# A change to a kernel

A Trainium2 kernel in raw Bass. Each change is traced through the code before it is run; then its result is given, and at the end why.

## The inputs

The reference program's inputs, by name, type and shape:

~~~text
L0_attn_hidden_states: float32 [1, 1024, 256]
L0_attn_in_proj_w: float32 [1024, 256]
L0_attn_conv_w: float32 [512, 1, 4]
L0_attn_conv_b: float32 [512]
L0_attn_x_proj_w: float32 [160, 512]
L0_attn_dt_proj_w: float32 [512, 128]
L0_attn_dt_proj_b: float32 [512]
L0_attn_A_log: float32 [512, 16]
L0_attn_D: float32 [512]
L0_attn_out_proj_w: float32 [256, 512]
L0_ffn_weight: float32 [256, 256]
L0_ffn_gate_w: float32 [8, 256]
L0_ffn_A_w: float32 [8, 16, 256]
L0_ffn_B_w: float32 [8, 256, 16]
L0_c: float32 [1, 256]
L0_wmod: float32 [256, 1536]
L1_attn_norm1_w: float32 [256]
L1_attn_wq: float32 [256, 128]
L1_attn_wk: float32 [256, 128]
L1_attn_wv: float32 [256, 256]
L1_attn_w_ig: float32 [256, 8]
L1_attn_b_ig: float32 [8]
L1_attn_w_fg: float32 [256, 8]
L1_attn_b_fg: float32 [8]
L1_attn_w_og: float32 [256, 256]
L1_attn_mh_w: float32 [256]
L1_attn_w_out: float32 [256, 256]
L1_attn_norm2_w: float32 [256]
L1_attn_w_gate: float32 [256, 1024]
L1_attn_w_up: float32 [256, 1024]
L1_attn_w_down: float32 [1024, 256]
L1_ffn_gate_w: float32 [16, 256]
L1_ffn_w1: bfloat16 [16, 176, 256]
L1_ffn_w2: bfloat16 [16, 256, 176]
L1_ffn_w3: bfloat16 [16, 176, 256]
L1_ffn_sw1: bfloat16 [352, 256]
L1_ffn_sw2: bfloat16 [256, 352]
L1_ffn_sw3: bfloat16 [352, 256]
L1_c: float32 [1, 256]
L1_wmod: float32 [256, 1536]
~~~

## The kernel

This version passes the check below. Parts that the changes do not touch are left out, as marked.

~~~python
from contextlib import ExitStack
import concourse.bass as bass
from concourse import mybir
P = 128
T = 1024
D = 256
KC = D // P
TC = T // P
HT = 512
NH = T // HT
HC = HT // P
E = 512
EC = E // P
NS = 16
TAPS = 4
R0 = 128
E0, RL = 8, 16
H, DV = 8, 32
QR = 32
HG = 2
VE = DV + 1
FF = 1024
FC = FF // P
E1 = 16
IC = 25
RC = 22
SC = IC - RC
QD = 32
WS = 64.0
LN_EPS, RMS_EPS = 1e-5, 1e-6
CAP = 15.0
ALU = mybir.AluOpType
ACT = mybir.ActivationFunctionType
AX_X = mybir.AxisListType.X
# ... lines 35 to 37 left out
def adaln_two_layers(nc, d, out):
    ctx = ExitStack()
    with ctx:
        def sem(name):
            return ctx.enter_context(nc.semaphore(name))
        def sbt(stack, name, shape, dt=F32):
            return stack.enter_context(nc.sbuf_tensor(name, shape, dt))
# ... lines 45 to 64 left out
        small0 = sbt(ctx, "small0", [P, EC, TAPS + 3])
# ... lines 66 to 87 left out
        wx = wmix[:, sizes[0]:sizes[0] + sizes[1]].rearrange("p (j r) -> p j r", j=EC)
        wdt = wmix[:, sizes[0] + sizes[1]:]
        wmod1 = wmix[:, 0:KC * 6 * D].rearrange("p (k n) -> p k n", k=KC)
        hc = sbt(mixer, "hc", [P, EC, T])
        gate = sbt(mixer, "gate", [P, EC, T])
        dt_ = sbt(mixer, "dt_", [P, EC, T])
# ... lines 94 to 165 left out
            dwh = sbt(moe, "dwh", [P, T], BF16)
            dwr = sbt(moe, "dwr", [P, T])
            sa_ = sbt(moe, "sa_", [P, 2, HT])
            gh1 = sbt(moe, "gh1", [P, 2, HT])
            g16 = sbt(moe, "g16", [P, 2, 2, HT], F16)
            xo = sbt(moe, "xo", [P, 2, D])
        layer1.close()
        ps = ctx.enter_context(nc.psum_tensor("ps", [P, 8, HT], F32))
        def banks(b, n, rows=P):
            return ps[0:rows, b:b + n, :].rearrange("p b f -> p (b f)")
        def over(ap, shape):
            return ap.broadcast_to(shape)
        ho_head = ks[:].rearrange("p c h n -> p (c h) n")
        ho_tok = ks[:].rearrange("p c h n -> p c (h n)")
        sq_tok = qT[:].rearrange("p g t -> p (g t)").rearrange("p (a n) -> p a n", n=DV)
        names = """ld_c ld_mod0 ld_mod ln_stat ld_x0 ld_x1 ld_const ld_win ld_mix ld_ffn0 ld_attn ld_gateup ld_moe
            ld_down c_silu c_wide mod_mm mod_col gate_raw tap0_done ld_mod1 zeroed ones_ready mod_raw sp_sub ln_var ln_sd ln_norm
            ln_T ln_h in_mm in_evac conv_done hc_ready x_mm dtr_ready bc_parts dt_mm sp_exp dt_ready u_rest u_ready
            aneg_ready bc_bcast bc_copied dA_ready dbu_done scan_done cmul_dve sum_done y_evac
            out_mm f0_mm soft_arg soft_exp f0_t f0_T f0_tT f0_lora sq_ready ss_mm rms_sd w_scaled v_sb o_sb rinv_ready
            g_scaled gu_used qbd_act qbd_dve qbd_pool q_mm k_mm q_sb k_sb v_mm z_in z_tanh z_exp z_ln lif_ready
            lif_T sp_rest sp_ln relu_done sp_w z_w v_ones rows_zero sg_ready enm_ready y_gated_a y_gated_b
            var_ready dwx_zero moe_prod row_parts row_tok tok_T rr_mm w_arg w_exp kT_T ks_ready state_mm
            state_done qg_mm qw_arg qw_exp qw_ready sbd_ready s_mm g_mm arg_ready arg_masked e_ready pr_ready
            intra_mm num_ready den_ready num_sq var_sd ho_ready ho_T hoT_ready wo_mm x1_ready sq2_ready ss2_mm
            rms2_sd gu_mm sil_ready gg_ready down_mm h_hi h_split z1_mm z1_exp dw_ready dw_T dw_parts up_mm
            moe_sil g_ready ghi_ready glo_ready acc_mm x_out stored act_step dve_step""".split()
        s = {n: sem(n) for n in names}
        block = ctx.enter_context(nc.Block())
        @block.sync
        def _(sp):
            def load(dst, name, signal):
                sp.dma_start(dst, d[name]).then_inc(s[signal], 16)
            xv = d["x"].rearrange("(c p) f -> p c f", p=P)
            sp.dma_start(x[:, 0:HC, :], xv[:, 0:HC, :]).then_inc(s["ld_x0"], 16)
            sp.dma_start(x[:, HC:TC, :], xv[:, HC:TC, :]).then_inc(s["ld_x1"], 16)
            load(ident[:], "ident", "ld_const")
            load(sel[:], "sel", "ld_const")
            load(rev[:], "rev", "ld_const")
            load(small1[:], "norm_w", "ld_const")
            load(win, "win", "ld_win")
            load(small0[:], "small0", "ld_mix")
            load(alog[:], "alog", "ld_mix")
            load(wx, "wx", "ld_mix")
            load(wdt, "wdt", "ld_mix")
            sp.dma_start(wmod0[:, :, 2 * D:], d["wmod"][0][:, :, 2 * D:]).then_inc(s["ld_mod"], 16)
            load(wo0[:], "wo0", "ld_ffn0")
            load(wf0[:], "wf0", "ld_ffn0")
            load(wlb[:], "wlb", "ld_ffn0")
            sp.wait_ge(s["in_mm"], 2 * EC)
            sp.dma_start(wmod1, d["wmod"][1]).then_inc(s["ld_mod1"], 16)
            sp.wait_ge(s["out_mm"], TC)
# ... lines 218 to 234 left out
        def _(pe):
            mm = nc.tensor.matmul
            def clear(b):
                return mm(ps[:, b, :], zero16[:, 0:P], zero16[:, :], start=True, stop=False)
            wmods = (wmod0, wmod1)
            def mod_columns(l, parts, b):
                for n in parts:
                    for f in range(KC):
                        for k in range(KC):
                            lo = (0, 1, 3, 4)[n] * D + f * P
                            last = mm(ps[:, b, n * KC + f:n * KC + f + 1], wmods[l][:, k, lo:lo + P],
                                      scs[:, l, k:k + 1], start=k == 0, stop=k == KC - 1)
                return last
            def mod_gates(l, b):
                for k in range(KC):
                    gates = wmods[l][:, k, :].rearrange("p (a b f) -> p a b f", a=2, b=3)[:, :, 2, :]
                    last = mm(ps[:, b, :], scb[:, l, k, :], gates, start=k == 0, stop=k == KC - 1)
                return last
            pe.wait_ge(s["ld_mod0"], 16)
            pe.wait_ge(s["c_silu"], 1)
            mod_columns(0, (0, 1), 7).then_inc(s["mod_mm"], 1)
            def ln_transposes(n, base):
                for th in range(NH):
                    pe.wait_ge(s["ln_norm"], TC * n + HC * (th + 1))
                    for k in range(KC):
                        for c in range(HC):
                            last = nc.tensor.transpose(ps[:, base + 2 * k + th, c * P:(c + 1) * P],
                                                       xn[:, th * HC + c, k * P:(k + 1) * P], ident[:])
                    last.then_inc(s["ln_T"], 1)
            pe.wait_ge(s["ld_const"], 64)
            pe.wait_ge(s["ones_ready"], 4)
            ln_transposes(0, 0)
            pe.wait_ge(s["ln_h"], 4)
            pe.wait_ge(s["ld_win"], 16)
            pe.wait_ge(s["mod_col"], 1)
            def in_proj(g, b):
                for th in range(NH):
                    for k in range(KC):
                        last = mm(ps[:, b + th, :], win[:, k, g * P:(g + 1) * P], hT[:, k, th * HT:(th + 1) * HT],
                                  start=k == 0, stop=k == KC - 1)
                last.then_inc(s["in_mm"], 1)
            for g, b in enumerate((4, 6, 0, 2)):
                in_proj(g, b)
            pe.wait_ge(s["in_evac"], EC)
            pe.wait_ge(s["ld_mix"], 64)
            for j in range(EC):
                pe.wait_ge(s["hc_ready"], j + 1)
                for th in range(NH):
                    rhs = hc[:, j, th * HT:(th + 1) * HT]
                    mm(ps[:, th, :], wx[:, j, 0:R0], rhs, start=j == 0, stop=j == EC - 1)
                    last = mm(ps[0:3 * QD, 2 + th, :], wx[:, j, R0:R0 + 3 * QD], rhs, start=j == 0, stop=j == EC - 1)
            last.then_inc(s["x_mm"], 1)
            pe.wait_ge(s["dtr_ready"], 1)
            for j, b in enumerate((4, 6, 0, 2)):
                if b == 2:
                    pe.wait_ge(s["bc_parts"], 1)
                for th in range(NH):
                    last = mm(ps[:, b + th, :], wdt[:, j * P:(j + 1) * P], dtr[:, th * HT:(th + 1) * HT],
                              start=True, stop=True)
                last.then_inc(s["dt_mm"], 1)
            pe.wait_ge(s["ld_mod"], 16)
            pe.wait_ge(s["relu_done"], 1)
            mod_columns(0, (2, 3), 4)
            pe.wait_ge(s["c_wide"], 1)
            mod_gates(0, 5).then_inc(s["mod_mm"], 1)
            for g, b in enumerate((6, 0, 2, 4)):
                if b == 4:
                    pe.wait_ge(s["gate_raw"], 1)
                else:
                    pe.wait_ge(s["relu_done"], g + 2)
                in_proj(EC + g, b)
            pe.wait_ge(s["bc_parts"], 1)
            pe.wait_ge(s["in_evac"], 2 * EC)
            for th in range(NH):
                def bcast(n, r, h):
                    toks = bcp[:, h * HT:(h + 1) * HT]
                    mm(ps[:, 4 + r % 2, :], sel[:, n, :], toks, start=True, stop=True)
                    mm(ps[:, 6 + r % 2, :], sel[:, n + NS, :], toks, start=True, stop=True)\
                        .then_inc(s["bc_bcast"], 1)
                def group(i, last_group):
                    for r in range(4):
                        n = 4 * i + r
                        it = NS * th + n
                        if not (last_group and th == NH - 1):
                            pe.wait_ge(s["bc_copied"], it + 3)
                            if last_group:
                                bcast(r, r, th + 1)
                            else:
                                bcast(n + 4, r, th)
                        pe.wait_ge(s["cmul_dve"], it + 1)
                        for j in range(EC):
                            last = mm(ps[:, j, :], ident[:], dA[:, r, j, :], start=False, stop=last_group and r == 3)
                        last.then_inc(s["sum_done"], 1)
                if th == 0:
                    for n in range(4):
                        if n >= 2:
                            pe.wait_ge(s["bc_copied"], n - 1)
                        bcast(n, n, 0)
                else:
                    pe.wait_ge(s["y_evac"], th)
                for j in range(EC):
# ... lines 336 to 340 left out
            for c in range(TC):
                if c == 0:
                    pe.wait_ge(s["y_gated_a"], 1)
                if c == HC:
                    pe.wait_ge(s["y_gated_b"], 1)
                for j in range(EC):
                    last = mm(ps[:, (4 + c) % 8, 0:D], hc[:, j, c * P:(c + 1) * P], wo0[:, j, :],
                              start=j == 0, stop=j == EC - 1)
                last.then_inc(s["out_mm"], 1)
# ... lines 350 to 376 left out
            def values_and_gates(c):
                b = 2 * (c % 3)
                if c >= 3:
                    pe.wait_ge(s["v_sb"], c - 2)
                    pe.wait_ge(s["o_sb"], c - 2)
                for k in range(KC):
                    mm(ps[:, b, 0:D + 2 * H], hT[:, k, c * P:(c + 1) * P], wvif[:, k, :], start=k == 0, stop=k == KC - 1)
                for k in range(KC):
                    last = mm(ps[:, b + 1, 0:D], hT[:, k, c * P:(c + 1) * P], wog[:, k, :], start=k == 0, stop=k == KC - 1)
                last.then_inc(s["v_mm"], 1)
            def project(w, g, b):
                for th in range(NH):
                    for k in range(KC):
                        last = mm(ps[:, b + th, :], w[:, k, g * P:(g + 1) * P],
                                  hT[:, k, th * HT:(th + 1) * HT], start=k == 0, stop=k == KC - 1)
                return last
            pe.wait_ge(s["gate_raw"], 2)
            for c in range(3):
                values_and_gates(c)
# ... lines 396 to 411 left out
            for a in range(2):
                for t in range(TC):
                    last = nc.tensor.transpose(ps[0:3 * QD, 4 * (1 - a) + t // HC, (t % HC) * P:(t % HC + 1) * P],
                                               lif[:, a, t, :], ident[:])
            last.then_inc(s["lif_T"], 1)
            project(wq, 1, 6).then_inc(s["q_mm"], 1)
            pe.wait_ge(s["row_tok"], 1)
# ... lines 419 to 456 left out
            def g_rows(c):
                if c:
                    pe.wait_ge(s["arg_ready"], c)
                for h in range(H):
                    last = mm(ps[:, 4 + h // 4, (h % 4) * P:(h % 4 + 1) * P], sel[:, h, :], gp[:, c * P:(c + 1) * P],
                              start=True, stop=True)
                last.then_inc(s["g_mm"], 1)
            def scores(c):
                if c >= 2:
                    pe.wait_ge(s["pr_ready"], c - 1)
                for g in range(HG):
                    last = mm(ps[:, 2 * (c % 2) + g, :], kT[:, g, c * P:(c + 1) * P],
                              qbd[:, g, c].rearrange("p r t -> p (r t)"), start=True, stop=True)
                last.then_inc(s["s_mm"], 1)
# ... lines 471 to 538 left out
            def down_first(c):
                clear(c)
                for k in range(KC):
                    mm(ps[:, c, k * P:(k + 1) * P], x1T[:, k, c * P:(c + 1) * P], ident[:], start=False, stop=False)
                for f in range(FC - 1):
                    mm(ps[:, c, 0:D], gg[:, f, c * P:(c + 1) * P], wd[:, f, :], start=False, stop=False)
            def down_last(c):
                mm(ps[:, c, 0:D], gg[:, FC - 1, c * P:(c + 1) * P], wd[:, FC - 1, :], start=False, stop=True)\
                    .then_inc(s["down_mm"], 1)
# ... lines 548 to 564 left out
            def up(ic, r, th, shared):
                half = slice(th * HT, (th + 1) * HT)
                for w, b in ((w1, 2), (w3, 4)):
                    for k in range(KC):
                        for part in range(2):
                            last = mm(ps[:, b + r, :], w[:, k, bass.ts(ic, P)], h16[:, part, k, half],
                                      start=(k == 0 and part == 0), stop=(k == KC - 1 and part == 1))
                if not shared:
                    last = mm(ps[:, 6 + r, :], selx[:, ic, :], dwp[:, half], start=True, stop=True)
                last.then_inc(s["up_mm"], 1)
            def down(m, ic, r, last_one):
                pe.wait_ge(s["glo_ready"], m + 1)
                for c in range(HC):
                    for part in range(2):
                        last = mm(ps[:, c // 2, (c % 2) * D:(c % 2 + 1) * D], g16[:, r, part, c * P:(c + 1) * P],
                                  w2[:, ic, :], start=False, stop=last_one and c % 2 == 1 and part == 1)
                last.then_inc(s["acc_mm"], 1)
# ... lines 582 to 618 left out
        def _(act):
            A = nc.scalar.activation
            step = [0]
            def then(ins):
                step[0] += 1
                ins.then_inc(s["act_step"], 1)
                act.wait_ge(s["act_step"], step[0])
            act.dma_start(cs[:], d["c"]).then_inc(s["ld_c"], 16)
            act.dma_start(wmod0[:, :, 0:2 * D], d["wmod"][0][:, :, 0:2 * D]).then_inc(s["ld_mod0"], 16)
            act.wait_ge(s["ld_c"], 16)
            A(scs[:], cs[:], ACT.Silu).then_inc(s["c_silu"], 1)
            def layernorm(n, layer, shift, scale, base):
                for th in range(NH):
                    chunks = slice(th * HC, (th + 1) * HC)
                    act.wait_ge(s["ln_var"], NH * n + th + 1)
                    A(sd[:, chunks], mv[:, chunks, 1], ACT.Sqrt, bias=eps[:, 1:2]).then_inc(s["ln_sd"], 1)
                for th in range(NH):
                    act.wait_ge(s["ln_T"], NH * n + th + 1)
                    if n in (0, 2):
                        act.wait_ge(s["mod_col"], 1 + n // 2)
                    for k in range(KC):
                        A(hT[:, k, th * HT:(th + 1) * HT], ps[:, base + 2 * k + th, :], ACT.Identity,
                          bias=modc[:, layer, shift, k:k + 1], scale=modc[:, layer, scale, k:k + 1])\
                            .then_inc(s["ln_h"], 1)
            act.wait_ge(s["ones_ready"], 4)
            layernorm(0, 0, 0, 1, 0)
            act.wait_ge(s["zeroed"], 3)
            act.wait_ge(s["ld_mix"], 64)
            def hc_silu(j):
                act.wait_ge(s["conv_done"], j + 1)
                A(hc[:, j, :], cv[:, j, :], ACT.Silu).then_inc(s["hc_ready"], 1)
            for g, b in enumerate((4, 6, 0, 2)):
                act.wait_ge(s["in_mm"], g + 1)
                A(hpad[:, g, TAPS - 1:], banks(b, 2), ACT.Copy).then_inc(s["in_evac"], 1)
                act.wait_ge(s["in_evac"], g + 1)
                A(cv[:, g, :], hpad[:, g, 0:T], ACT.Identity, scale=small0[:, g, 0:1], bias=small0[:, g, 4:5])\
                    .then_inc(s["tap0_done"], 1)
                if g:
                    hc_silu(g - 1)
            hc_silu(EC - 1)
            act.wait_ge(s["ld_mix"], 64)
            then(A(alog[:], alog[:], ACT.Exp))
            nc.scalar.mul(aneg[:], alog[:], -1.0).then_inc(s["aneg_ready"], 1)
            act.wait_ge(s["x_mm"], 1)
            A(dtr[:], banks(0, 2), ACT.Copy).then_inc(s["dtr_ready"], 1)
            for j, b in enumerate((4, 6, 0, 2)):
                act.wait_ge(s["dt_mm"], j + 1)
                A(cv[:, j, :], banks(b, 2), ACT.Abs, bias=small0[:, j, 5:6])
                A(dt_[:, j, :], banks(b, 2), ACT.Relu, bias=small0[:, j, 5:6]).then_inc(s["relu_done"], 1)
            act.wait_ge(s["relu_done"], EC)
            for j in range(EC):
                A(cv[:, j, :], cv[:, j, :], ACT.Exp, scale=-1.0).then_inc(s["sp_exp"], 1)
                act.wait_ge(s["sp_exp"], j + 1)
                A(hpad[:, j, 0:T], cv[:, j, :], ACT.Identity, bias=ones[:, 0:1]).then_inc(s["sp_w"], 1)
            for j in range(EC):
                act.wait_ge(s["sp_rest"], j + 1)
                A(hpad[:, j, 0:T], hpad[:, j, 0:T], ACT.Ln).then_inc(s["sp_ln"], 1)
            for g, b in enumerate((6, 0, 2, 4)):
                act.wait_ge(s["in_mm"], EC + g + 1)
                A(gate[:, g, :], banks(b, 2), ACT.Silu).then_inc(s["in_evac"], 1)
            act.wait_ge(s["dt_ready"], EC)
            act.wait_ge(s["aneg_ready"], 1)
            for th in range(NH):
                half = slice(th * HT, (th + 1) * HT)
                def copy_bc(it, r, first):
                    act.wait_ge(s["bc_bcast"], it + 1)
                    if not first:
                        act.wait_ge(s["cmul_dve"], it - 3)
                    A(bsb[:, r % 4, :], ps[:, 4 + r % 2, :], ACT.Copy)
                    A(csb[:, r % 4, :], ps[:, 6 + r % 2, :], ACT.Copy).then_inc(s["bc_copied"], 1)
                def group(i, first, last_group):
                    for r in range(4):
                        it = NS * th + 4 * i + r
                        if not first:
                            act.wait_ge(s["sum_done"], it - 3)
                        for j in range(EC):
                            last = A(dA[:, r, j, :], dt_[:, j, half], ACT.Exp, scale=aneg[:, 4 * i + r, j:j + 1])
                        last.then_inc(s["dA_ready"], 1)
                        if not (last_group and r >= 2 and th == NH - 1):
                            copy_bc(it + 2, r + 2, first and r < 2)
                if th == 0:
                    for n in range(2):
                        copy_bc(n, n, True)
                    group(0, True, False)
                with act.Fori(1 if th == 0 else 0, NS // 4 - 1) as i:
                    group(i, False, False)
                group(NS // 4 - 1, False, True)
# ... lines 706 to 708 left out
            act.wait_ge(s["f0_T"], 1)
            A(ffn0_tT, banks(0, 2), ACT.Copy).then_inc(s["f0_tT"], 1)
            layernorm(2, 1, 0, 1, 4)
            act.wait_ge(s["ln_h"], 12)
            for k in range(KC):
                A(sq[:, k, :], hT[:, k, :], ACT.Square).then_inc(s["sq_ready"], 1)
            act.wait_ge(s["ss_mm"], 1)
            A(rinv[:, 0], ps[:, 6, 0:TC], ACT.Sqrt, scale=1.0 / D, bias=eps[:, 0:1]).then_inc(s["rms_sd"], 1)
            act.wait_ge(s["rinv_ready"], 1)
            for c in range(TC):
# ... lines 719 to 723 left out
            A(lw[:, 0], zt[:, :, H:2 * H], ACT.Exp, scale=-CAP).then_inc(s["z_exp"], 1)
            act.wait_ge(s["z_w"], 1)
            A(lw[:, 2], lw[:, 1], ACT.Ln).then_inc(s["z_ln"], 1)
            for g in range(HG):
                act.wait_ge(s["q_mm"], g + 1)
                nc.scalar.mul(qT[:, g, :], banks((2, 6)[g], 2), 0.25).then_inc(s["q_sb"], 1)
            act.wait_ge(s["tok_T"], 1)
            A(agt[:, 2].rearrange("p c h -> p (c h)"), ps[:, 2, 2 * TC * H:3 * TC * H], ACT.Exp, scale=-1.0)\
                .then_inc(s["enm_ready"], 1)
            act.wait_ge(s["q_sb"], HG)
            act.wait_ge(s["v_ones"], 3)
            for g, r in ((0, 2), (0, 3), (1, 2), (1, 3)):
                rows = slice(QD * r, QD * (r + 1))
# ... lines 737 to 744 left out
            def head_squares(th):
                heads = slice(th * HC * H, (th + 1) * HC * H)
                act.wait_ge(s["den_ready"], th + 1)
                A(sq_tok[:, heads], ho_head[:, heads], ACT.Square).then_inc(s["num_sq"], 1)
            def sums_out(c):
                act.wait_ge(s["intra_mm"], c + 1)
                A(num[:, c].rearrange("p h v -> p (h v)"), ps[:, 6 + c % 2, 0:H * VE], ACT.Copy).then_inc(s["num_ready"], 1)
# ... lines 752 to 760 left out
            def head_root(th):
                heads = slice(th * HC, (th + 1) * HC)
                act.wait_ge(s["var_ready"], th + 1)
                A(nden[:, 2, heads], nden[:, 1, heads], ACT.Sqrt, scale=1.0 / DV, bias=eps[:, 0:1]).then_inc(s["var_sd"], 1)
            def hoT_out(th):
                act.wait_ge(s["ho_T"], th + 1)
                for k in range(KC):
                    A(hoT[:, k, th * HT:(th + 1) * HT], ps[:, 2 * k + th, :], ACT.Copy).then_inc(s["hoT_ready"], 1)
# ... lines 769 to 778 left out
            act.wait_ge(s["ss2_mm"], 1)
            A(sd2[:, 0, :], banks(4, 2), ACT.Sqrt, scale=1.0 / D, bias=eps[:, 0:1]).then_inc(s["rms2_sd"], 1)
            for f in range(FC):
                act.wait_ge(s["g_scaled"], f + 1)
                A(sil[:, f % 2, :], sil[:, f % 2, :], ACT.Silu).then_inc(s["sil_ready"], 1)
            layernorm(3, 1, 2, 3, 0)
            act.wait_ge(s["z1_mm"], 1)
            A(ga_[:].rearrange("p c e -> p (c e)"), ps[:, 0, 0:TC * E1], ACT.Exp, scale=-1.0).then_inc(s["z1_exp"], 1)
            for th in range(NH):
                def silu(ic, r, first):
                    m = IC * th + ic
                    act.wait_ge(s["up_mm"], m + 1)
                    if not first:
                        act.wait_ge(s["g_ready"], m - 1)
                    A(sa_[:, r, :], ps[:, 2 + r, :], ACT.Silu).then_inc(s["moe_sil"], 1)
                if th == 0:
                    silu(0, 0, True)
                    silu(1, 1, True)
                with act.Fori(1 if th == 0 else 0, IC // 2) as i:
                    for j in range(2):
                        silu(2 * i + j, (th + j) % 2, False)
                silu(IC - 1, th, False)
        @block.gpsimd
        def _(pool):
            tt = nc.gpsimd.tensor_tensor
            nc.gpsimd.memset(ones[:], 1.0).then_inc(s["ones_ready"], 1)
            nc.gpsimd.memset(zero16[:], 0.0).then_inc(s["ones_ready"], 1)
            nc.gpsimd.memset(eps[:, 0:1], RMS_EPS).then_inc(s["ones_ready"], 1)
            nc.gpsimd.memset(eps[:, 1:2], LN_EPS).then_inc(s["ones_ready"], 1)
            nc.gpsimd.memset(hpad[:, :, 0:TAPS - 1], 0.0).then_inc(s["zeroed"], 1)
            pool.wait_ge(s["zeroed"], 1)
            nc.gpsimd.memset(bcp[3 * QD:P, :], 0.0).then_inc(s["zeroed"], 1)
            pool.wait_ge(s["zeroed"], 2)
            nc.gpsimd.memset(carry[:], 0.0).then_inc(s["zeroed"], 1)
            pool.wait_ge(s["zeroed"], 3)
            for j in range(2):
                pool.wait_ge(s["dt_ready"], j + 1)
                tt(u[:, j, :], dt_[:, j, :], hc[:, j, :], ALU.mult).then_inc(s["u_ready"], 1)
            pool.wait_ge(s["dt_ready"], EC)
            pool.wait_ge(s["u_ready"], 2)
            pool.wait_ge(s["u_rest"], 2)
            def dbu(it, r, th, first):
                pool.wait_ge(s["bc_copied"], it + 1)
                if not first:
                    pool.wait_ge(s["cmul_dve"], it - 3)
                tt(pb[:, r], u[:, :, th * HT:(th + 1) * HT], over(bsb[:, r, :].unsqueeze(1), [P, EC, HT]), ALU.mult)\
                    .then_inc(s["dbu_done"], 1)
            for r in range(4):
                dbu(r, r, 0, True)
            with pool.Fori(1, NS // 4) as i:
                for r in range(4):
                    dbu(4 * i + r, r, 0, False)
            with pool.Fori(0, NS // 4) as i:
                for r in range(4):
                    dbu(4 * i + r + NS, r, 1, False)
            pool.wait_ge(s["y_evac"], 1)
            tt(hc[:, :, 0:HT], hc[:, :, 0:HT], gate[:, :, 0:HT], ALU.mult).then_inc(s["y_gated_a"], 1)
            pool.wait_ge(s["out_mm"], TC)
            nc.gpsimd.memset(vext[:, :, :, DV:VE], 1.0).then_inc(s["v_ones"], 1)
            pool.wait_ge(s["v_ones"], 1)
            nc.gpsimd.memset(gp[3 * QD:P, :], 0.0).then_inc(s["v_ones"], 1)
            pool.wait_ge(s["v_ones"], 2)
            nc.gpsimd.memset(qbd[:], 0.0).then_inc(s["v_ones"], 1)
            pool.wait_ge(s["v_ones"], 3)
            nc.gpsimd.memset(sbd[:], 0.0).then_inc(s["v_ones"], 1)
            pool.wait_ge(s["v_ones"], 4)
            nc.gpsimd.memset(lif[:], 0.0).then_inc(s["rows_zero"], 1)
            pool.wait_ge(s["rows_zero"], 1)
            nc.gpsimd.memset(rowM[0:3 * QD, :], 0.0).then_inc(s["rows_zero"], 1)
            pool.wait_ge(s["rows_zero"], 2)
            pool.wait_ge(s["ld_attn"], 7 * 16)
            for k in range(KC):
# ... lines 851 to 865 left out
            pool.wait_ge(s["ld_attn"], 7 * 16)
            tt(sg[:], sg[:], over(mhw[:].unsqueeze(1), [P, TC, D]), ALU.mult).then_inc(s["sg_ready"], 1)
            for c in range(TC):
                pool.wait_ge(s["arg_ready"], c + 1)
# ... lines 870 to 878 left out
            for th in range(NH):
                def low_part(ic, r):
                    m = IC * th + ic
                    pool.wait_ge(s["ghi_ready"], m + 1)
                    tt(g16[:, r, 1, :], gh1[:, r, :], g16[:, r, 0, :], ALU.subtract).then_inc(s["glo_ready"], 1)
                with pool.Fori(0, IC // 2) as i:
                    for j in range(2):
# ... lines 886 to 888 left out
        def _(dve):
            V = nc.vector
            step = [0]
            def then(ins):
                step[0] += 1
                ins.then_inc(s["dve_step"], 1)
                dve.wait_ge(s["dve_step"], step[0])
            dve.wait_ge(s["c_silu"], 1)
            V.tensor_copy(scb[:], over(scs[:].unsqueeze(3), [P, 2, KC, P])).then_inc(s["c_wide"], 1)
            def ln_stats(n, th):
                if n == 0:
                    dve.wait_ge(s[f"ld_x{th}"], 16)
                for c in range(th * HC, (th + 1) * HC):
                    V.bn_stats(st[:, c, :], x[:, c, :]).then_inc(s["ln_stat"], 1)
                for c in range(th * HC, (th + 1) * HC):
                    dve.wait_ge(s["ln_stat"], TC * n + c + 1)
                    last = V.bn_aggr(mv[:, c, :], st[:, c, :])
                last.then_inc(s["ln_var"], 1)
            def ln_norm(n, th):
                chunks = slice(th * HC, (th + 1) * HC)
                dve.wait_ge(s["ln_sd"], NH * n + th + 1)
                then(V.reciprocal(rs[:, chunks], sd[:, chunks]))
                for c in range(th * HC, (th + 1) * HC):
                    V.tensor_scalar(xn[:, c, :], x[:, c, :], mv[:, c, 0:1], rs[:, c:c + 1], ALU.subtract, ALU.mult)\
                        .then_inc(s["ln_norm"], 1)
            def update_and_layernorm(n, ready, psum, g):
                for c in range(0, TC, 2):
                    ready(c)
                    then(V.tensor_tensor(tmpx[:], psum(c), over(g.unsqueeze(1), [P, 2, D]), ALU.mult))
                    then(V.tensor_tensor(x[:, c:c + 2, :], x[:, c:c + 2, :], tmpx[:], ALU.add))
                    if c == HC - 2:
                        ln_stats(n, 0)
                    if c == HC:
                        ln_norm(n, 0)
                ln_stats(n, 1)
                ln_norm(n, 1)
# ... lines 925 to 930 left out
            dve.wait_ge(s["mod_raw"], 1)
            V.tensor_scalar(modc[:, 0, 1, :], modc[:, 0, 1, :], 1.0, None, ALU.add).then_inc(s["mod_col"], 1)
            dve.wait_ge(s["ld_mix"], 64)
            dve.wait_ge(s["zeroed"], 3)
            for j in range(EC):
                dve.wait_ge(s["tap0_done"], j + 1)
                w = small0[:, j, :]
                for k in range(1, TAPS):
                    last = V.scalar_tensor_tensor(cv[:, j, :], hpad[:, j, k:k + T], w[:, k:k + 1], cv[:, j, :],
                                                  ALU.mult, ALU.add)
                    if k < TAPS - 1:
                        then(last)
                last.then_inc(s["conv_done"], 1)
            def mods_out(l, parts, columns, gates):
                lo, hi = parts
                V.tensor_copy(gbc[:, l], ps[:, gates, :].rearrange("p (a f) -> p a f", a=2))
                then(V.tensor_copy(modc[:, l, lo:hi].rearrange("p n f -> p (n f)"), ps[:, columns, lo * KC:hi * KC]))
                for n in range(lo + 1, hi, 2):
                    last = V.tensor_scalar(modc[:, l, n, :], modc[:, l, n, :], 1.0, None, ALU.add)
                last.then_inc(s["gate_raw"], 1)
            def clamp_gates(l):
                g = gbc[:, l]
                then(V.scalar_tensor_tensor(gt1[:], g, -1.0, g, ALU.mult, ALU.max))
                V.tensor_scalar(gt1[:], gt1[:], 0.25, None, ALU.max)
                then(V.tensor_scalar(gt2[:], g, 0.0, 2.0, ALU.is_ge, ALU.mult))
                then(V.scalar_tensor_tensor(g, gt2[:], -1.0, gt1[:], ALU.add, ALU.mult))
            def three_parts(dst, src, high, rest, done):
                a, b, c = (slice(QD * q, QD * (q + 1)) for q in range(3))
                then(V.tensor_copy(high[0:3 * QD], src))
                V.tensor_copy(dst[a], high[a])
                then(V.tensor_tensor(rest[0:3 * QD], src, high[0:3 * QD], ALU.subtract))
                V.tensor_copy(dst[b], rest[b])
                then(V.tensor_copy(high[c], rest[c]))
                V.tensor_tensor(dst[c], rest[c], high[c], ALU.subtract).then_inc(done, 1)
            dve.wait_ge(s["x_mm"], 1)
            three_parts(bcp, banks(2, 2, 3 * QD), bch, bcr, s["bc_parts"])
            dve.wait_ge(s["mod_mm"], 2)
            mods_out(0, (2, 4), 4, 5)
            dve.wait_ge(s["gate_raw"], 1)
            clamp_gates(0)
            for j in range(EC):
                dve.wait_ge(s["sp_w"], j + 1)
                V.scalar_tensor_tensor(cv[:, j, :], hpad[:, j, 0:T], -1.0, cv[:, j, :], ALU.add, ALU.subtract)\
                    .then_inc(s["sp_rest"], 1)
                dve.wait_ge(s["sp_rest"], j + 1)
                V.tensor_tensor(dt_[:, j, :], dt_[:, j, :], cv[:, j, :], ALU.subtract).then_inc(s["sp_sub"], 1)
            for j in range(EC):
                dve.wait_ge(s["sp_sub"], j + 1)
                dve.wait_ge(s["sp_ln"], j + 1)
                V.tensor_tensor(dt_[:, j, :], dt_[:, j, :], hpad[:, j, 0:T], ALU.add).then_inc(s["dt_ready"], 1)
            dve.wait_ge(s["dt_ready"], EC)
            for j in range(2, EC):
                V.tensor_tensor(u[:, j, :], dt_[:, j, :], hc[:, j, :], ALU.mult).then_inc(s["u_rest"], 1)
            def y_out(th):
                half = slice(th * HT, (th + 1) * HT)
                dve.wait_ge(s["sum_done"], NS * (th + 1))
                for j in range(EC):
                    last = V.scalar_tensor_tensor(hc[:, j, half], hc[:, j, half], small0[:, j, 6:7], ps[:, j, :],
                                                  ALU.mult, ALU.add)
                last.then_inc(s["y_evac"], 1)
            def scan_first(n, r, th):
                start = 0.0 if th == 0 else carry[:, n, 0:1]
                dve.wait_ge(s["dA_ready"], NS * th + n + 1)
                dve.wait_ge(s["dbu_done"], NS * th + n + 1)
                V.tensor_tensor_scan(pb[:, r, 0, :], dA[:, r, 0, :], pb[:, r, 0, :], start, ALU.mult, ALU.add)
            def scan_rest(n, r, th):
                for j in range(1, EC):
                    start = 0.0 if th == 0 else carry[:, n, j:j + 1]
                    last = V.tensor_tensor_scan(pb[:, r, j, :], dA[:, r, j, :], pb[:, r, j, :], start, ALU.mult, ALU.add)
                last.then_inc(s["scan_done"], 1)
            def scan_step(n, r, th, next_th):
                m = 0 if next_th != th else n + 1
                if next_th < NH:
                    scan_first(m, (r + 1) % 4, next_th)
                dve.wait_ge(s["scan_done"], NS * th + n + 1)
                if th == 0:
                    V.tensor_copy(carry[:, n, :], pb[:, r, :, HT - 1])
                if next_th < NH:
                    scan_rest(m, (r + 1) % 4, next_th)
                dve.wait_ge(s["bc_copied"], NS * th + n + 1)
                V.tensor_tensor(dA[:, r], pb[:, r], over(csb[:, r, :].unsqueeze(1), [P, EC, HT]), ALU.mult)\
                    .then_inc(s["cmul_dve"], 1)
            scan_first(0, 0, 0)
            scan_rest(0, 0, 0)
            for th in range(NH):
                if th:
                    scan_step(0, 0, th, th)
                    y_out(th - 1)
                    for r in range(1, 4):
                        scan_step(r, r, th, th)
                with dve.Fori(1 if th else 0, NS // 4 - 1) as i:
                    for r in range(4):
                        scan_step(4 * i + r, r, th, th)
# ... lines 1024 to 1026 left out
            dve.wait_ge(s["y_evac"], NH)
            V.tensor_tensor(hc[:, :, HT:T], hc[:, :, HT:T], gate[:, :, HT:T], ALU.mult).then_inc(s["y_gated_b"], 1)
            def out_ready(c):
                dve.wait_ge(s["out_mm"], c + 2)
# ... lines 1031 to 1034 left out
                def wide(a):
                    return over(a.unsqueeze(2), [P, TC, e])
# ... lines 1037 to 1056 left out
            then(V.tensor_reduce(gr[:, 0], v, AX_X, ALU.max))
            V.tensor_tensor(v, v, over(gr[:, 0].unsqueeze(2), [P, TC, E0]), ALU.subtract).then_inc(s["soft_arg"], 1)
            dve.wait_ge(s["soft_exp"], 1)
            then(V.tensor_reduce(gr[:, 1], ga_[:, :, 0:E0], AX_X, ALU.add))
# ... lines 1061 to 1070 left out
            def lora_ready(c):
                dve.wait_ge(s["f0_lora"], c + 2)
# ... lines 1073 to 1075 left out
            mods_out(1, (0, 4), 2, 3)
            dve.wait_ge(s["gate_raw"], 2)
            dve.sem_inc(s["mod_col"], 1)
            clamp_gates(1)
# ... lines 1080 to 1090 left out
            dve.wait_ge(s["k_mm"], 1)
            V.tensor_copy(kT[:, 0, :], banks(4, 2)).then_inc(s["k_sb"], 1)
            dve.wait_ge(s["rows_zero"], 2)
            dve.wait_ge(s["z_tanh"], 1)
            for q in range(3):
                V.tensor_scalar(lif[:, 1, :, QD * q:QD * q + H], zt[:, :, 0:H], CAP, None, ALU.mult)
            dve.wait_ge(s["z_exp"], 1)
            V.tensor_scalar(lw[:, 1], lw[:, 0], 1.0, None, ALU.add).then_inc(s["z_w"], 1)
            dve.wait_ge(s["z_w"], 1)
            then(V.tensor_scalar(lw[:, 3], lw[:, 1], -1.0, None, ALU.add))
            then(V.tensor_tensor(lw[:, 3], lw[:, 0], lw[:, 3], ALU.subtract))
# ... lines 1102 to 1108 left out
            dve.wait_ge(s["k_mm"], 2)
            V.tensor_copy(kT[:, 1, :], banks(0, 2)).then_inc(s["k_sb"], 1)
            dve.wait_ge(s["lif_T"], 1)
            R3 = slice(0, 3 * QD)
            then(V.tensor_tensor_scan(rowF[R3, :], banks(4, 2, 3 * QD), rowM[R3, :], 0.0, ALU.add, ALU.add))
            then(V.tensor_tensor(rowA[R3, :], banks(0, 2, 3 * QD), rowF[R3, :], ALU.subtract))
            then(V.tensor_tensor_scan(rowG[R3, :], rowA[R3, :], rowA[R3, :], -1e30, ALU.max, ALU.max))
            V.tensor_tensor(rowM[R3, :], rowF[R3, :], rowG[R3, :], ALU.add).then_inc(s["row_tok"], 1)
            dve.wait_ge(s["row_tok"], 1)
            three_parts(gp, rowG[R3, :], gh, rowF, s["row_parts"])
            dve.wait_ge(s["tok_T"], 1)
            dve.wait_ge(s["enm_ready"], 1)
            V.tensor_copy(agt[:, 0:2].rearrange("p a c h -> p (a c h)"), ps[:, 2, 0:2 * TC * H])
            dve.wait_ge(s["rr_mm"], 1)
# ... lines 1123 to 1125 left out
            V.tensor_tensor(wkt[:], agt[:, 0], ends, ALU.subtract)
            V.tensor_tensor(dec[:, :, 1:], rrow[:, :, 0:TC - 1], rrow[:, :, 1:], ALU.subtract).then_inc(s["w_arg"], 1)
            for g in range(HG):
                dve.wait_ge(s["qg_mm"], g + 1)
# ... lines 1130 to 1147 left out
            for c in range(TC - 1):
# ... lines 1149 to 1158 left out
                dve.wait_ge(s["state_done"], c + 1)
            dve.wait_ge(s["v_ones"], 4)
            for r in range(4):
                rows = slice(QD * r, QD * (r + 1))
                last = V.tensor_copy(sbd[rows, :, :, r, :], states[rows])
            last.then_inc(s["sbd_ready"], 1)
            def exponent(c):
                dve.wait_ge(s["g_mm"], c + 1)
                if c >= 2:
                    dve.wait_ge(s["pr_ready"], c - 1)
                V.tensor_tensor(arg[:, c % 2], over(agt[:, 0, c, :].unsqueeze(2), [P, H, P]),
                                banks(4, 2).rearrange("p (h t) -> p h t", h=H), ALU.subtract)\
                    .then_inc(s["arg_ready"], 1)
            nv = num[:].rearrange("p c h v -> p (c h) v")
            flat = [nden[:, a].rearrange("p c h -> p (c h)") for a in range(3)]
            def normalised(th):
                cs_ = slice(th * HC, (th + 1) * HC)
                heads = slice(th * HC * H, (th + 1) * HC * H)
                own = over(rinv[:, 1, cs_].unsqueeze(2), [P, HC, H])
                dve.wait_ge(s["num_ready"], HC * (th + 1))
                den = num[:, cs_, :, DV]
                then(V.scalar_tensor_tensor(nden[:, 0, cs_], den, -1.0, den, ALU.mult, ALU.max))
                then(V.tensor_tensor(nden[:, 0, cs_], nden[:, 0, cs_], own, ALU.mult))
                then(V.tensor_tensor(nden[:, 0, cs_], nden[:, 0, cs_], agt[:, 2, cs_], ALU.max))
                then(V.reciprocal(nden[:, 1, cs_], nden[:, 0, cs_]))
                then(V.tensor_tensor(nden[:, 1, cs_], nden[:, 1, cs_], own, ALU.mult))
                V.tensor_tensor(ho_head[:, heads], nv[:, heads, 0:DV], over(flat[1][:, heads].unsqueeze(2), [P, HC * H, DV]),
                                ALU.mult).then_inc(s["den_ready"], 1)
            def head_sums(th):
                heads = slice(th * HC * H, (th + 1) * HC * H)
                dve.wait_ge(s["num_sq"], th + 1)
                V.tensor_reduce(flat[1][:, heads], sq_tok[:, heads], AX_X, ALU.add).then_inc(s["var_ready"], 1)
            def head_outputs(th):
                heads = slice(th * HC * H, (th + 1) * HC * H)
                toks = slice(th * HC, (th + 1) * HC)
                dve.wait_ge(s["var_sd"], th + 1)
                then(V.reciprocal(flat[0][:, heads], flat[2][:, heads]))
                then(V.tensor_tensor(ho_head[:, heads], ho_head[:, heads],
                                     over(flat[0][:, heads].unsqueeze(2), [P, HC * H, DV]), ALU.mult))
                V.tensor_tensor(ho_tok[:, toks], ho_tok[:, toks], sg[:, toks], ALU.mult).then_inc(s["ho_ready"], 1)
            dve.wait_ge(s["sg_ready"], 1)
            dve.wait_ge(s["enm_ready"], 1)
            dve.wait_ge(s["qbd_act"], 4)
            dve.wait_ge(s["qbd_pool"], 2)
            exponent(0)
            for c in range(TC):
                if c + 1 < TC:
                    exponent(c + 1)
                dve.wait_ge(s["e_ready"], c + 1)
                dve.wait_ge(s["s_mm"], c + 1)
                if c >= 2:
                    dve.wait_ge(s["intra_mm"], c - 1)
                V.scalar_tensor_tensor(pr[:, c % 2].rearrange("p h t -> p (h t)"), banks(2 * (c % 2), 2),
                                       rinv[:, 1, c:c + 1], arg[:, c % 2].rearrange("p h t -> p (h t)"),
                                       ALU.mult, ALU.mult).then_inc(s["pr_ready"], 1)
                if c == TC - 2:
                    normalised(0)
            head_sums(0)
            head_outputs(0)
            normalised(1)
            head_sums(1)
            head_outputs(1)
            for th in range(NH):
                half = slice(th * HT, (th + 1) * HT)
                for m in range(KC):
                    dve.wait_ge(s["wo_mm"], KC * th + m + 1)
                    V.tensor_tensor(x1T[:, m, half], hT[:, m, half], ps[:, 4 + 2 * m + th, :], ALU.add)\
                        .then_inc(s["x1_ready"], 1)
            dve.wait_ge(s["rms2_sd"], 1)
            then(V.reciprocal(sd2[:, 1], sd2[:, 0]))
            for f in range(FC):
                b = 4 * (f % 2)
                dve.wait_ge(s["gu_mm"], f + 1)
                V.tensor_tensor(sil[:, f % 2, :], banks(b, 2), sd2[:, 1], ALU.mult).then_inc(s["g_scaled"], 1)
                dve.wait_ge(s["sil_ready"], f + 1)
                V.tensor_tensor(gg[:, f, :], sil[:, f % 2, :], banks(b + 2, 2), ALU.mult).then_inc(s["gu_used"], 1)
                dve.wait_ge(s["gu_used"], f + 1)
                V.tensor_tensor(gg[:, f, :], gg[:, f, :], sd2[:, 1], ALU.mult).then_inc(s["gg_ready"], 1)
            def down_ready(c):
                dve.wait_ge(s["down_mm"], c + 2)
            update_and_layernorm(3, down_ready, lambda c: ps[:, c:c + 2, 0:D], gbc[:, 1, 0, :])
# ... lines 1240 to 1242 left out
            dve.wait_ge(s["h_hi"], 1)
            V.tensor_tensor(h16[:, 1], hT[:], h16[:, 0], ALU.subtract).then_inc(s["h_split"], 1)
            dve.wait_ge(s["z1_exp"], 1)
            then(V.tensor_scalar(gl[:], ga_[:], 1.0, None, ALU.add))
            then(V.reciprocal(gl[:], gl[:]))
            top2(gl[:], E1, 1.0)
# ... lines 1249 to 1253 left out
            def high_part(m, r, first):
                dve.wait_ge(s["g_ready"], m + 1)
                if not first:
                    dve.wait_ge(s["acc_mm"], m - 1)
                V.tensor_copy(g16[:, r, 0, :], gh1[:, r, :]).then_inc(s["ghi_ready"], 1)
            def gated_shared(m, first):
                r = m % 2
                dve.wait_ge(s["moe_sil"], m + 1)
                if not first:
                    dve.wait_ge(s["glo_ready"], m - 1)
                V.scalar_tensor_tensor(gh1[:, r, :], sa_[:, r, :], 1.0 / WS, ps[:, 4 + r, :], ALU.mult, ALU.mult)\
                    .then_inc(s["g_ready"], 1)
                high_part(m, r, first)
            def gated(th, ic, r):
                m = IC * th + SC + ic
                dve.wait_ge(s["moe_sil"], m + 1)
                V.tensor_tensor(sa_[:, r, :], sa_[:, r, :], ps[:, 4 + r, :], ALU.mult).then_inc(s["moe_prod"], 1)
                dve.wait_ge(s["moe_prod"], RC * th + ic + 1)
                dve.wait_ge(s["glo_ready"], m - 1)
                V.tensor_tensor(gh1[:, r, :], sa_[:, r, :], ps[:, 6 + r, :], ALU.mult).then_inc(s["g_ready"], 1)
                high_part(m, r, False)
# ... lines 1275 to 1293 left out
def program(nc, arrays):
    d = {}
    for name, a in arrays.items():
        t = nc.dram_tensor(f"in_{name}_dram", a.shape, mybir.dt.from_np(a.dtype), kind="ExternalInput").ap()
        d[name] = t
    out = nc.dram_tensor("out_0_dram", (T, D), F32, kind="ExternalOutput").ap()
    adaln_two_layers(nc, d, out)
def _rows(w):
    import numpy as np
    return np.ascontiguousarray(w.reshape(-1, 128, w.shape[1]).transpose(1, 0, 2))
def _heads_apart(w):
    import numpy as np
    o = np.zeros((w.shape[0], 8, 32), w.dtype)
    o[:, :, :16] = w.reshape(w.shape[0], 8, 16)
    return o.reshape(w.shape[0], 256)
# ... lines 1309 to 1315 left out
    cols = lambda v: v.reshape(-1, 128).T
# ... lines 1317 to 1344 left out
    def all_rows(routed, shared):
        m = cat([routed.reshape(-1, D), shared], 0)
        return cat([m, np.zeros((IC * P - m.shape[0], D), m.dtype)], 0)
# ... lines 1348 to 1365 left out
~~~

## The check

Each version is built for the chip and then run in the instruction-level simulator with its race detector on. The run must end, and the outputs must be finite and agree with the reference within bounds. A version can fail by a data race, a semaphore race, a deadlock, NaN or inf, wrong values, a read of memory that it has not written, or a refusal by the build. The simulator fills memory that was never written with NaN and refuses most reads of bytes that still belong to an earlier tile.

## Change 1, to the kernel above

~~~diff
--- before.py
+++ after.py
@@ -184,7 +184,7 @@
             aneg_ready bc_bcast bc_copied dA_ready dbu_done scan_done cmul_dve sum_done y_evac
             out_mm f0_mm soft_arg soft_exp f0_t f0_T f0_tT f0_lora sq_ready ss_mm rms_sd w_scaled v_sb o_sb rinv_ready
             g_scaled gu_used qbd_act qbd_dve qbd_pool q_mm k_mm q_sb k_sb v_mm z_in z_tanh z_exp z_ln lif_ready
-            lif_T sp_rest sp_ln relu_done sp_w z_w v_ones rows_zero sg_ready enm_ready y_gated_a y_gated_b
+            lif_T sp_rest sp_ln relu_done abs_done bc_mm sp_w z_w v_ones rows_zero sg_ready enm_ready y_gated_a y_gated_b
             var_ready dwx_zero moe_prod row_parts row_tok tok_T rr_mm w_arg w_exp kT_T ks_ready state_mm
             state_done qg_mm qw_arg qw_exp qw_ready sbd_ready s_mm g_mm arg_ready arg_masked e_ready pr_ready
             intra_mm num_ready den_ready num_sq var_sd ho_ready ho_T hoT_ready wo_mm x1_ready sq2_ready ss2_mm
@@ -275,17 +275,31 @@
                 last.then_inc(s["in_mm"], 1)
             for g, b in enumerate((4, 6, 0, 2)):
                 in_proj(g, b)
+            pe.wait_ge(s["in_evac"], 1)
+            in_proj(EC, 4)
+            def x_proj(j, b, cols):
+                for th in range(NH):
+                    last = mm(ps[0:cols.stop - cols.start, b + th, :], wx[:, j, cols], hc[:, j, th * HT:(th + 1) * HT],
+                              start=j == 0, stop=j == EC - 1)
+                return last
+            rank, bc = slice(0, R0), slice(R0, R0 + 3 * QD)
             pe.wait_ge(s["in_evac"], EC)
             pe.wait_ge(s["ld_mix"], 64)
-            for j in range(EC):
+            for j in range(2):
                 pe.wait_ge(s["hc_ready"], j + 1)
-                for th in range(NH):
-                    rhs = hc[:, j, th * HT:(th + 1) * HT]
-                    mm(ps[:, th, :], wx[:, j, 0:R0], rhs, start=j == 0, stop=j == EC - 1)
-                    last = mm(ps[0:3 * QD, 2 + th, :], wx[:, j, R0:R0 + 3 * QD], rhs, start=j == 0, stop=j == EC - 1)
+                x_proj(j, 0, rank)
+                x_proj(j, 2, bc)
+            for j in range(2, EC):
+                pe.wait_ge(s["hc_ready"], j + 1)
+                last = x_proj(j, 0, rank)
             last.then_inc(s["x_mm"], 1)
+            for j in range(2, EC):
+                last = x_proj(j, 2, bc)
+            last.then_inc(s["bc_mm"], 1)
             pe.wait_ge(s["dtr_ready"], 1)
             for j, b in enumerate((4, 6, 0, 2)):
+                if b == 4:
+                    pe.wait_ge(s["in_evac"], EC + 1)
                 if b == 2:
                     pe.wait_ge(s["bc_parts"], 1)
                 for th in range(NH):
@@ -293,18 +307,18 @@
                               start=True, stop=True)
                 last.then_inc(s["dt_mm"], 1)
             pe.wait_ge(s["ld_mod"], 16)
+            pe.wait_ge(s["abs_done"], 1)
             pe.wait_ge(s["relu_done"], 1)
             mod_columns(0, (2, 3), 4)
             pe.wait_ge(s["c_wide"], 1)
             mod_gates(0, 5).then_inc(s["mod_mm"], 1)
-            for g, b in enumerate((6, 0, 2, 4)):
-                if b == 4:
-                    pe.wait_ge(s["gate_raw"], 1)
-                else:
-                    pe.wait_ge(s["relu_done"], g + 2)
+            for g, b in ((1, 6), (2, 0), (3, 2)):
+                pe.wait_ge(s["abs_done"], g + 1)
+                pe.wait_ge(s["relu_done"], g + 1)
                 in_proj(EC + g, b)
             pe.wait_ge(s["bc_parts"], 1)
             pe.wait_ge(s["in_evac"], 2 * EC)
+            pe.wait_ge(s["gate_raw"], 1)
             for th in range(NH):
                 def bcast(n, r, h):
                     toks = bcp[:, h * HT:(h + 1) * HT]
@@ -655,6 +669,8 @@
                     .then_inc(s["tap0_done"], 1)
                 if g:
                     hc_silu(g - 1)
+            act.wait_ge(s["in_mm"], EC + 1)
+            A(gate[:, 0, :], banks(4, 2), ACT.Silu).then_inc(s["in_evac"], 1)
             hc_silu(EC - 1)
             act.wait_ge(s["ld_mix"], 64)
             then(A(alog[:], alog[:], ACT.Exp))
@@ -663,9 +679,8 @@
             A(dtr[:], banks(0, 2), ACT.Copy).then_inc(s["dtr_ready"], 1)
             for j, b in enumerate((4, 6, 0, 2)):
                 act.wait_ge(s["dt_mm"], j + 1)
-                A(cv[:, j, :], banks(b, 2), ACT.Abs, bias=small0[:, j, 5:6])
-                A(dt_[:, j, :], banks(b, 2), ACT.Relu, bias=small0[:, j, 5:6]).then_inc(s["relu_done"], 1)
-            act.wait_ge(s["relu_done"], EC)
+                A(cv[:, j, :], banks(b, 2), ACT.Abs, bias=small0[:, j, 5:6]).then_inc(s["abs_done"], 1)
+            act.wait_ge(s["abs_done"], EC)
             for j in range(EC):
                 A(cv[:, j, :], cv[:, j, :], ACT.Exp, scale=-1.0).then_inc(s["sp_exp"], 1)
                 act.wait_ge(s["sp_exp"], j + 1)
@@ -673,7 +688,7 @@
             for j in range(EC):
                 act.wait_ge(s["sp_rest"], j + 1)
                 A(hpad[:, j, 0:T], hpad[:, j, 0:T], ACT.Ln).then_inc(s["sp_ln"], 1)
-            for g, b in enumerate((6, 0, 2, 4)):
+            for g, b in ((1, 6), (2, 0), (3, 2)):
                 act.wait_ge(s["in_mm"], EC + g + 1)
                 A(gate[:, g, :], banks(b, 2), ACT.Silu).then_inc(s["in_evac"], 1)
             act.wait_ge(s["dt_ready"], EC)
@@ -811,6 +826,9 @@
             pool.wait_ge(s["zeroed"], 2)
             nc.gpsimd.memset(carry[:], 0.0).then_inc(s["zeroed"], 1)
             pool.wait_ge(s["zeroed"], 3)
+            for j in range(EC):
+                pool.wait_ge(s["sp_rest"], j + 1)
+                tt(dt_[:, j, :], dt_[:, j, :], cv[:, j, :], ALU.subtract).then_inc(s["sp_sub"], 1)
             for j in range(2):
                 pool.wait_ge(s["dt_ready"], j + 1)
                 tt(u[:, j, :], dt_[:, j, :], hc[:, j, :], ALU.mult).then_inc(s["u_ready"], 1)
@@ -962,18 +980,20 @@
                 V.tensor_copy(dst[b], rest[b])
                 then(V.tensor_copy(high[c], rest[c]))
                 V.tensor_tensor(dst[c], rest[c], high[c], ALU.subtract).then_inc(done, 1)
-            dve.wait_ge(s["x_mm"], 1)
+            dve.wait_ge(s["bc_mm"], 1)
             three_parts(bcp, banks(2, 2, 3 * QD), bch, bcr, s["bc_parts"])
+            for j, b in enumerate((4, 6, 0, 2)):
+                dve.wait_ge(s["dt_mm"], j + 1)
+                V.tensor_scalar(dt_[:, j, :], banks(b, 2), small0[:, j, 5:6], 0.0, ALU.add, ALU.max)\
+                    .then_inc(s["relu_done"], 1)
+            for j in range(EC):
+                dve.wait_ge(s["sp_w"], j + 1)
+                V.scalar_tensor_tensor(cv[:, j, :], hpad[:, j, 0:T], -1.0, cv[:, j, :], ALU.add, ALU.subtract)\
+                    .then_inc(s["sp_rest"], 1)
             dve.wait_ge(s["mod_mm"], 2)
             mods_out(0, (2, 4), 4, 5)
             dve.wait_ge(s["gate_raw"], 1)
             clamp_gates(0)
-            for j in range(EC):
-                dve.wait_ge(s["sp_w"], j + 1)
-                V.scalar_tensor_tensor(cv[:, j, :], hpad[:, j, 0:T], -1.0, cv[:, j, :], ALU.add, ALU.subtract)\
-                    .then_inc(s["sp_rest"], 1)
-                dve.wait_ge(s["sp_rest"], j + 1)
-                V.tensor_tensor(dt_[:, j, :], dt_[:, j, :], cv[:, j, :], ALU.subtract).then_inc(s["sp_sub"], 1)
             for j in range(EC):
                 dve.wait_ge(s["sp_sub"], j + 1)
                 dve.wait_ge(s["sp_ln"], j + 1)
@@ -1214,8 +1234,8 @@
                 if c == TC - 2:
                     normalised(0)
             head_sums(0)
+            normalised(1)
             head_outputs(0)
-            normalised(1)
             head_sums(1)
             head_outputs(1)
             for th in range(NH):
~~~

### Trace

1. The diff, hunk by hunk.
   - Names: `abs_done` and `bc_mm` are added.
   - PE, projections: after four `in_proj`, a wait on `in_evac` 1, then `in_proj(EC, 4)` into banks 4 and 5. The x projection is split into rank (banks 0, 1, `x_mm`) and bc (banks 2, 3, `bc_mm`). The dt matmuls into bank 4 wait for `in_evac` 5.
   - PE, gates: `mod_columns` waits for `abs_done` and `relu_done`; three gate projections remain; the `gate_raw` wait moves to before the scan.
   - ACT: gate 0 `Silu` comes early from banks 4, 5; `Relu` is removed; `Abs` signals `abs_done`; the gate loop has three trips.
   - Pool: four subtractions `dt_ - cv`, signalling `sp_sub`.
   - DVE: three_parts waits for `bc_mm`; a relu reads PSUM into `dt_`; `sp_rest` moves before mods_out.
   - DVE, heads: `normalised(1)` moves ahead of `head_outputs(0)`.

2. Early gate projection. Are banks 4, 5 free? Group 0 sat there; its evacuation `A(hpad[:, g, TAPS - 1:], banks(b, 2), ACT.Copy).then_inc(s["in_evac"], 1)` gives `in_evac` 1, which PE awaits. The fifth `in_proj` makes `in_mm` 5, and ACT waits `EC + 1` = 5. Its `Silu` makes `in_evac` 5, since the four copies precede it on the FIFO ACT queue. Later groups 1, 2, 3 give `in_mm` 6, 7, 8, against ACT waits `EC + g + 1` of 6, 7, 8. The final `in_evac` is 8, equal to `2 * EC`. The wmod1 load still sees 8. Counts agree.

3. Does ACT stall PE or itself there? `Silu` on gate 0 waits only for matmuls needing `in_evac` 1 and loaded weights. `hc_silu(3)` follows and depends on `conv_done` 4, which needs `tap0_done` 4, already issued. No circle.

4. Split x projection. Trips j=0,1 write banks 0 to 3 with start at j=0; j=2,3 finish rank with stop at j=3, then bc finishes. Rank and bc lie in separate banks, so no start clears the other group. All four `hc_ready` waits precede the bc finish. ACT reads banks 0, 1 after `x_mm` while PE still writes 2, 3; those are different banks. DVE reads banks 2, 3 after `bc_mm`.

5. dt matmuls. j=0 into 4, 5 after `in_evac` 5; j=1 into 6, 7, empty since `in_evac` 4; j=2 into 0, 1 after `dtr_ready`; j=3 into 2, 3 after `bc_parts`. DVE signals `bc_parts` before it enters the relu loop, so its wait for `dt_mm` 4 is met. No deadlock.

6. Who reads those banks? ACT:
   `act.wait_ge(s["dt_mm"], j + 1)` then `A(cv[:, j, :], banks(b, 2), ACT.Abs, ...)`.
   DVE: `dve.wait_ge(s["dt_mm"], j + 1)` then `V.tensor_scalar(dt_[:, j, :], banks(b, 2), ...)`.
   For j=0 both need `dt_mm` 1 and read banks 4, 5, all 128 partitions. Does any line order them? ACT's earlier waits are `in_mm`, `conv_done`, `ld_mix`, `x_mm`; DVE's are `bc_mm` and its own steps. Neither waits for `abs_done` or `relu_done` before the read. `abs_done` is awaited by PE and by ACT only after all four reads; `relu_done` by PE only.

7. Does a read against a read matter? The Trainium skill's page on PSUM states that two different engines on one bank and quadrant at the same time raise PSUM_COLLISION, ScalarE-read with VectorE-read included, with wrong data returned. The printed code respects this elsewhere: DVE awaits `enm_ready` before copying `ps[:, 2, 0:2 * TC * H]`, although ACT only read other columns of bank 2 and wrote `agt[:, 2]`, which that copy does not touch. That wait serves the bank alone.

8. Could timing part the two? For j=0 to 2, DVE is first busy with six three_parts operations, so ACT probably finishes its `Abs` earlier. For j=3 both depend on `bc_parts`, and DVE has three relus before its j=3 read while ACT has none left. Thus overlap may not arise in one simulated timing, but no semaphore establishes it. A detector working on ordering reports j=0 already; one that needs overlapping times, or ignores read pairs, would not.

9. Relu operand legality. `tensor_scalar` on VectorE has one PSUM tensor input, an SBUF pointer scalar and an immediate; output goes to SBUF fp32. `small0` was awaited by DVE through `ld_mix` 64. Legal.

10. Pool subtraction. Does `sp_rest` j+1 cover the write of `dt_[:, j]`? All four relus precede the `sp_rest` instructions on DVE's strict FIFO queue. The skill does not let a DVE write be read on DVE unsynchronised, but here the reader is Pool, waiting on a later DVE completion. `cv` is written by that same signalled instruction. DVE's `dt_ready` addition waits `sp_sub` j+1, so Pool's write is ordered. `u` reads wait for `dt_ready`. Only Pool increments `sp_sub`.

11. Moved `sp_rest` loop. It waits for `sp_w`, from ACT after `abs_done` 4, independent of mods_out. `Ln` waits `sp_rest` and then overwrites `hpad`, already read by that `sp_rest` instruction. PE's `mod_columns` awaits both readers of banks 4, 5; `gate_raw` is reached afterwards. Gate projections for 6, 0, 2 await both counts 2, 3, 4. The scan's broadcasts into 4 to 7 follow `gate_raw` 1 and `in_evac` 8. This closes.

12. Head reorder. `normalised(1)` writes the second half of `nden[:, 0]`, `nden[:, 1]` and `ho_head`; `head_outputs(0)` touches the first half. `den_ready` 2 merely comes earlier, and `num_ready` 8 comes from intra matmuls whose `pr_ready` was already given. ACT lines 769 to 778 are left out, so the order of root and squares there is unseen; an earlier signal blocks no printed wait.

13. Weighing. Semaphore counts, matmul groups and the Pool handoff hold. One place has nothing ordering it: ACT `Abs` and DVE relu on the same banks after the same `dt_mm`. The forecast is a PSUM bank conflict reported as a data race, first at banks 4, 5; the remaining doubt is whether the detector counts unordered reads that do not overlap in its timing.

Verdict before the run: it fails with a data race (chance of passing: 35 in 100).

### Result

The version failed with a data race.

~~~text
PsumBankConflict: PSUM bank conflict (core 0): DVE READ(ps) and the earlier Activation READ(ps) both use PSUM bank 4, partitions 0-31, and nothing orders them: the earlier instruction is Activation instruction #26 and engine DVE is only synchronized with Activation instructions through #25.
Prior Instruction I-1784 : ACT Activation wait:S[dt_mm]>=1 out=[dt.float32@cv_set:[[4096, 128], [1, 1024]]] in=[dt.float32@ps_set+2048:[[4096, 128], [1, 1024]], dt.float32@small0_set+5:[[28, 128], [1, 1]], 1, 0] func=ActivationFunctionType.Abs  update:S[abs_done]++1
Current Instruction I-2758 : DVE TensorScalarPtr wait:S[dt_mm]>=1 out=[dt.float32@dt__set:[[4096, 128], [1, 1024]]] in=[dt.float32@ps_set+2048:[[4096, 128], [1, 1024]], dt.float32@small0_set+5:[[28, 128], [1, 1]], 0] op0=AluOpType.add reverse0=False op1=AluOpType.max reverse1=False apply_transpose=False is_tensor_scalar_addr=False is_scalar_tensor_tensor=False is_tensor_tensor_scan=False negate_second_output=False  update:S[relu_done]++1
~~~

## Trying a fix

Step 6 found it. I-1784, ACT `Abs`, and I-2758, the DVE relu, both read bank 4 after `dt_mm` 1, and DVE is synchronized only through Activation #25, one short of #26. A repair has to order each of the four read pairs; `abs_done` already counts them.

~~~diff
--- before.py
+++ after.py
@@ -985,4 +985,5 @@
             for j, b in enumerate((4, 6, 0, 2)):
                 dve.wait_ge(s["dt_mm"], j + 1)
+                dve.wait_ge(s["abs_done"], j + 1)
                 V.tensor_scalar(dt_[:, j, :], banks(b, 2), small0[:, j, 5:6], 0.0, ALU.add, ALU.max)\
                     .then_inc(s["relu_done"], 1)
~~~

With `abs_done` at j + 1, ACT has finished reading the pair of banks before the relu of the same j starts. `Abs` waits only for `dt_mm`, and the last dt matmuls need `bc_parts`, which DVE signals before this loop, so no circle forms. No count changes. The remaining risk is the moved `normalised(1)`: left-out ACT or PE lines might need `ho_ready` 1 before the last sums, though that seems unlikely. Chance of passing: 87 in 100.

The patched version passed the check.

The pass confirms that the wait on `abs_done` j + 1 closes the conflict on all four bank pairs; the patched version was not run on a chip. The patch cures the fault and gives up only the overlap of `Abs` and relu on one pair; relu j may still run beside a later `Abs`. The forecast's doubt about `normalised(1)` was a guess at left-out lines, and no deadlock came. The early gate, the Pool subtractions and the head reorder were not tested alone.

## Why change 1 failed

The deciding rule is in the Trainium skill's PSUM page: two different engines on one bank and quadrant have to be kept apart, two reads included. A shared wait on the producer, `dt_mm`, gives no order between its two readers.

What order there was from ACT to DVE ran through `dtr_ready` and `dt_mm`, and it ended at ACT's copy into `dtr`, the instruction just before the first `Abs`. In the kernel before the change both readers were ACT instructions, in turn on one queue.

A chip can be harmed: the skill gives ScalarE reads against VectorE reads as raising PSUM_COLLISION with mostly wrong data if they overlap in time. Whether they would overlap here was not run.

The trace in hindsight. The forecast was right. Step 6 decided it, by asking which wait orders the two readers of banks 4 and 5; step 7 supplied the rule that reads count too.

Step 5 is inexact in "empty since `in_evac` 4": banks 6 and 7 held group g=1, whose copy is the second, so they are empty at `in_evac` 2; 4 is a value that PE waits for, so the order that step 5 needs there holds. Step 6's lists of earlier waits are incomplete, though no wait left off them orders the two reads.

Step 8's timing was a guess, and step 12 leans on left-out ACT lines; the patched version keeps the head reorder and passed. The first result answers the doubt in steps 8 and 13 as far as its message goes: it reports the two reads at j=0 because nothing orders them, and it gives no times.

To carry over. When one of two readers of the same PSUM bank and quadrant moves to another engine, look for a wait that orders the two reads: a shared wait on the producer does not, and two reads conflict as well.
